# A change to a kernel

A Trainium2 kernel in Tile for eight cores. Each change is traced through the code before it is run; then its result is given, and at the end why.

## The inputs

From the reference program:

~~~python
kernel_name = 'mk_prb_d1_jaxref_r8_6bd542'
~~~

The reference program's inputs, by name, type and shape, before any split over the cores:

~~~text
L0_attn_x: bfloat16 [8, 512, 128]
L0_attn_delta: bfloat16 [128, 2, 1]
L0_attn_alpha: bfloat16 [128, 2, 1]
L0_attn_beta: bfloat16 [128, 2, 1]
L0_attn_gamma: bfloat16 [128, 2]
L0_attn_omega: bfloat16 [128]
L0_ffn_Wg: bfloat16 [4, 128, 4]
L0_ffn_bg: bfloat16 [4, 4]
L0_ffn_W1: bfloat16 [4, 128, 512]
L0_ffn_b1: bfloat16 [4, 512]
L0_ffn_W2: bfloat16 [4, 512, 128]
L0_ffn_b2: bfloat16 [4, 128]
~~~

## The kernel

This version passes the check below.

~~~python
from contextlib import ExitStack
import concourse.bass as bass
from concourse import mybir
from concourse.kernels.custom_comms.operand import get_peer_info
from concourse.libnrt import ArmIdentity
from concourse.masks import make_identity
BF = mybir.dt.bfloat16
F32 = mybir.dt.float32
ALU = mybir.AluOpType
ACTF = mybir.ActivationFunctionType
ENG = mybir.EngineType
P = 128
C = 4
E = 4
J = 4
R = 4
ORDER = (1, 2, 3, 0)
LASTE = ORDER[-1]
ARMS = 128
def input_shard_spec():
    return {"L0_attn_x": (("core_a", "core_b", "hbm"), None, None)}
def rank0_of(arm):
    base = arm.logical - arm.logical % 8
    for k in range(ARMS):
        a = ArmIdentity(k, n=ARMS)
        if a.logical == base:
            return a.pa
    raise AssertionError
def kernel(tc, ins, outs):
    nc = tc.nc
    out = outs[0]
    with ExitStack() as ctx:
        const = ctx.enter_context(tc.sbuf_pool(name="const", bufs=1))
        work = ctx.enter_context(tc.sbuf_pool(name="work", bufs=2))
        hpool = ctx.enter_context(tc.sbuf_pool(name="hpool", bufs=6))
        ps_h = ctx.enter_context(tc.psum_pool(name="ps_h", bufs=4))
        ps_y = ctx.enter_context(tc.psum_pool(name="ps_y", bufs=2))
        ps_c = ctx.enter_context(tc.psum_pool(name="ps_c", bufs=1))
        x_sb = const.tile([P, C, P], BF, name="x_sb")
        xin = ins["L0_attn_x"][0].rearrange("(p c) d -> p c d", c=C)
        w1 = const.tile([P, E, 512], BF, name="w1")
        w2 = const.tile([P, E, J, P], BF, name="w2")
        prm = const.tile([P, 9], BF, name="prm")
        b1 = const.tile([P, E, J], BF, name="b1")
        wg = const.tile([P, R, E], BF, name="wg")
        bgb = const.tile([P, R, E], BF, name="bgb")
        b2r = const.tile([P, P], BF, name="b2r")
        bd = const.tile([P, C, P], BF, name="bd")
        ident = const.tile([P, P], BF, name="ident")
        every = [const.tile([P, 7, 256], BF, name=f"every{h}") for h in range(2)]
        def load_w1(e):
            nc.sync.dma_start(w1[:, e, :], ins["L0_ffn_W1"][e])
        def load_w2(e):
            nc.sync.dma_start(w2[:, e], ins["L0_ffn_W2"][e].rearrange("(p j) h -> p j h", j=J))
        def load_w(e):
            load_w1(e)
            load_w2(e)
        nc.sync.dma_start(x_sb[:, 0:2, :], xin[:, 0:2, :])
        nc.sync.dma_start(x_sb[:, 2:4, :], xin[:, 2:4, :])
        load_w1(ORDER[0])
        nc.sync.dma_start(b1[:], ins["L0_ffn_b1"].rearrange("e (p j) -> p e j", j=J))
        nc.sync.dma_start(prm[:, 0:2], ins["L0_attn_delta"].rearrange("d n o -> d (n o)"))
        nc.sync.dma_start(prm[:, 2:4], ins["L0_attn_alpha"].rearrange("d n o -> d (n o)"))
        nc.sync.dma_start(wg[:], ins["L0_ffn_Wg"].rearrange("r h e -> h r e"))
        nc.sync.dma_start(bgb[:].rearrange("p r e -> p (r e)"), ins["L0_ffn_bg"].rearrange("(o r) e -> o (r e)", o=1).to_broadcast([P, R * E]))
        load_w2(ORDER[0])
        load_w(ORDER[1])
        nc.sync.dma_start(prm[:, 4:6], ins["L0_attn_beta"].rearrange("d n o -> d (n o)"))
        nc.sync.dma_start(prm[:, 6:8], ins["L0_attn_gamma"][:, :])
        nc.sync.dma_start(prm[:, 8:9], ins["L0_attn_omega"].rearrange("(d o) -> d o", o=1))
        warm = const.tile([P, P], BF, name="warm")
        nc.vector.memset(warm[:], 0.0)
        eps = const.tile([P, 1], F32, name="eps")
        nc.vector.memset(eps[:], 1e-5)
        nc.vector.memset(b2r[:], 0.0)
        make_identity(nc, ident[:])
        nc.vector.memset(every[0][:], 0.0)
        nc.gpsimd.memset(every[1][:], 0.0)
        nc.gpsimd.memset(bd[:], 0.0)
        sel = const.tile([P, P], BF, name="sel")
        nc.gpsimd.memset(sel[:], 0.0)
        for g in range(4):
            nc.gpsimd.memset(sel[32 * g : 32 * g + 1, :], 1.0)
        cwpad = const.tile([P, C, 32], BF, name="cwpad")
        nc.gpsimd.memset(cwpad[:], 0.0)
        for g in range(4):
            nc.sync.dma_start(b2r[32 * g : 32 * g + E, :], ins["L0_ffn_b2"][:, :])
        load_w(ORDER[2])
        load_w(ORDER[3])
        cc = ctx.enter_context(tc.collective(replica_groups=[list(range(8))], shared_outs=[every[0][:], every[1][:]], sems=2))
        b1f = const.tile([P, E, J], F32, name="b1f")
        curt = [ps_c.tile([P, 256], F32, name=f"curps{h}") for h in range(2)]
        curps = [t[:] for t in curt]
        base = const.tile([P, C, P], F32, name="base")
        xn = const.tile([P, C, P], BF, name="xn")
        q = const.tile([P, 2], F32, name="q")
        cf = const.tile([P, 3], F32, name="cf")
        sc = const.tile([P, 2, 512], BF, name="sc")
        xt = const.tile([P, P, C], BF, name="xt")
        xt2 = xt[:].rearrange("h p c -> h (p c)")
        ms = tc.manual_schedule(engines={ENG.PE, ENG.Activation, ENG.DVE})
        ctx.enter_context(ms)
        wps = ps_y.tile([P, 4, P], F32, name="wps", tag="y")
        for i in range(8):
            nc.tensor.matmul(wps[:], warm[:], warm[:].rearrange("p (o m) -> p o m", o=1).to_broadcast([P, 4, P]), start=(i == 0), stop=(i == 7), skip_group_check=True)
        gdum = work.tile([P, 1], F32, name="gdum")
        nc.scalar.activation(gdum[:], eps[:], ACTF.Abs_reciprocal_sqrt)
        st = work.tile([P, C, 6], F32, name="st")
        mv = work.tile([P, C, 2], F32, name="mv")
        rstd = work.tile([P, C], F32, name="rstd")
        for half in range(2):
            cs = (2 * half, 2 * half + 1)
            for c in cs:
                nc.vector.bn_stats(st[:, c, :], x_sb[:, c, :])
            for c in cs:
                nc.vector.bn_aggr(mv[:, c, :], st[:, c, :])
            nc.scalar.activation(rstd[:, cs[0] : cs[0] + 2], mv[:, cs[0] : cs[0] + 2, 1], ACTF.Abs_reciprocal_sqrt, bias=eps[:])
        nc.scalar.activation(gdum[:], eps[:], ACTF.Gelu_apprx_tanh)
        def emit_xn(c):
            nc.vector.tensor_scalar(xn[:, c, :], x_sb[:, c, :], mv[:, c, 0:1], rstd[:, c : c + 1], ALU.subtract, ALU.mult)
        curT = None
        def new_cur():
            nonlocal curT
            curT = work.tile([P, 512], BF, name="curT")
        def tr(src_c, half, first=False):
            for i in range(2):
                nc.tensor.matmul(curps[half][:, i * P : (i + 1) * P], src_c(2 * half + i), ident[:], start=(first and i == 0), stop=True, skip_group_check=True)
        def copy_cur(half):
            nc.vector.tensor_copy(curT[:, half * 256 : half * 256 + 256], curps[half])
        def finish_cur(k):
            r, e, j, half, _ = all_units[k]
            sm = [hpool.tile([P, P], BF, name=f"smq{i}") for i in range(2)]
            for i in range(2):
                cs = slice(i * P, i * P + P)
                nc.vector.tensor_tensor(sm[i][:], hmt[k][:, cs], cwb[r][:, half * 256 + i * P : half * 256 + i * P + P], ALU.mult)
            for i in range(2):
                nc.tensor.matmul(curps[half][:, i * P : i * P + P], w2[:, e, j, :], sm[i][:], start=False, stop=True, skip_group_check=True)
            return sm
        new_cur()
        for c in range(C):
            emit_xn(c)
        nc.vector.tensor_copy(b1f[:], b1[:])
        for half in range(2):
            tr(lambda c: xn[:, c, :], half, first=True)
            copy_cur(half)
        all_units = []
        first_e = [(f"F{h}{j}", j, i) for i, h in enumerate("AB") for j in range(J)]
        mid_e = [[(f"{n}{j}", j, None) for j in range(J)] for n in "MN"]
        last_e = [(f"L{h}{j}", j, i) for i, h in enumerate("AB") for j in range(J)]
        all_units = []
        start_e = [(f"F{h}{j}", j, i) for i, h in enumerate("AB") for j in (0, 1)] + [(f"F{j}", j, None) for j in (2, 3)]
        for r in range(R):
            zones = [first_e if r else start_e] + mid_e + [last_e]
            all_units += [(r, ORDER[z], j, half, lab) for z, zone in enumerate(zones) for lab, j, half in zone]
        hps = {}
        ytile = {}
        def cols(half):
            return slice(0, 512) if half is None else slice(half * 256, half * 256 + 256)
        def emit_w1(k):
            r, e, j, half, _ = all_units[k]
            t = ps_h.tile([P, 512], F32, name="h_ps", tag="h")
            n = 512 if half is None else 256
            nc.tensor.matmul(t[:, 0:n], w1[:, e, j::J], curT[:, cols(half)], start=True, stop=True)
            hps[k] = t
        hmt = {}
        cwb = {}
        def emit_act(k):
            r, e, j, half, _ = all_units[k]
            hm = hpool.tile([P, 512], BF, name="hm")
            n = 512 if half is None else 256
            nc.scalar.activation(hm[:, 0:n], hps.pop(k)[:, 0:n], ACTF.Gelu_apprx_tanh, bias=b1f[:, e, j : j + 1])
            hmt[k] = hm
        def emit_scale(k, eng):
            r, e, j, half, _ = all_units[k]
            sm = hpool.tile([P, 256], BF, name="sm")
            eng.tensor_tensor(sm[:], hmt[k][:, 0:256], cwb[r][:, cols(half)], ALU.mult)
            hmt[k] = sm
        def emit_w2(k):
            r, e, j, half, _ = all_units[k]
            hm = hmt[k]
            if e == LASTE and r < R - 1:
                nc.tensor.matmul(curps[half], w2[:, e, j, :], hm[:], start=False, stop=True, skip_group_check=True)
                return
            c0 = 2 * half if half else 0
            for c in range(c0, c0 + (4 if half is None else 2)):
                key = (r, e, c // 2 if e == LASTE else None)
                first = key not in ytile
                if first:
                    ytile[key] = ps_y.tile([P, C, P], F32, name="y_ps", tag="y")
                nc.tensor.matmul(ytile[key][:, c, :], hm[:, (c - c0) * P : (c - c0 + 1) * P], w2[:, e, j, :], start=first, stop=(j == J - 1), skip_group_check=True)
        lgps = {}
        def emit_logits(r, half):
            if half == 0:
                lgps[r] = ps_y.tile([P, C, E], F32, name="lg_ps", tag="y")
            for c in (2 * half, 2 * half + 1):
                nc.tensor.matmul(lgps[r][:, c, :], curT[:, c * P : (c + 1) * P], wg[:, r, :], start=(c == 0), stop=True, skip_group_check=True)
        gate = {}
        def emit_gate1(r):
            lg = work.tile([P, C, E], F32, name="lg")
            nc.vector.tensor_tensor(lg[:], lgps[r][:], bgb[:, r : r + 1, :].to_broadcast([P, C, E]), ALU.add)
            hi = work.tile([P, C, 2], F32, name="hi")
            lo = work.tile([P, C, 2], F32, name="lo")
            nc.vector.tensor_tensor(hi[:], lg[:, :, 0:2], lg[:, :, 2:4], ALU.max)
            nc.vector.tensor_tensor(lo[:], lg[:, :, 0:2], lg[:, :, 2:4], ALU.min)
            m = work.tile([P, C, 4], F32, name="m")
            nc.vector.tensor_tensor(m[:, :, 0], hi[:, :, 0], hi[:, :, 1], ALU.max)
            nc.vector.tensor_tensor(m[:, :, 1], hi[:, :, 0], hi[:, :, 1], ALU.min)
            nc.vector.tensor_tensor(m[:, :, 2], lo[:, :, 0], lo[:, :, 1], ALU.max)
            nc.vector.tensor_tensor(m[:, :, 1], m[:, :, 1], m[:, :, 2], ALU.max)
            nc.vector.tensor_tensor(m[:, :, 2], m[:, :, 0], m[:, :, 1], ALU.add)
            d = work.tile([P, C, E], F32, name="d")
            nc.vector.scalar_tensor_tensor(d[:], lg[:], 2.0, m[:, :, 2:3].to_broadcast([P, C, E]), ALU.mult, ALU.subtract)
            msk = work.tile([P, C, E], F32, name="msk")
            nc.vector.tensor_tensor(msk[:], lg[:], m[:, :, 1:2].to_broadcast([P, C, E]), ALU.is_ge)
            nc.vector.tensor_scalar(msk[:], msk[:], 0.5, None, ALU.mult)
            gate[r] = (d, msk)
        def emit_gate_act(r):
            d, msk = gate[r]
            t = work.tile([P, C, E], F32, name="t")
            nc.scalar.activation(t[:], d[:], ACTF.Tanh, scale=0.5)
            gate[r] = (t, msk)
        def emit_gate2(r):
            t, msk = gate[r]
            cw = work.tile([P, C, E], F32, name="cw")
            nc.vector.scalar_tensor_tensor(cwpad[:, :, 0:E], t[:], 1.0, msk[:], ALU.add, ALU.mult)
            nc.vector.scalar_tensor_tensor(cw[:], t[:], 1.0, msk[:], ALU.add, ALU.mult)
            gate[r] = cw
        def emit_bd():
            ct = work.tile([P, C, 32], BF, name="ct")
            nc.vector.transpose(ct[:], cwpad[:])
            for g in range(4):
                gs = slice(32 * g, 32 * g + 32)
                nc.gpsimd.tensor_copy(bd[gs, :, gs], ct[gs, :, :])
        def emit_b2(half):
            nc.tensor.matmul(curps[half], b2r[:], bd[:, 2 * half : 2 * half + 2, :], start=False, stop=True, skip_group_check=True)
        def emit_cwb(r):
            t = ps_y.tile([P, 512], F32, name="cb_ps", tag="y")
            nc.tensor.matmul(t[:], sel[:], bd[:].rearrange("p c n -> p (c n)"), start=True, stop=True)
            s_ = work.tile([P, 512], BF, name="cwb")
            nc.vector.tensor_copy(s_[:], t[:])
            cwb[r] = s_
        bz = {}
        def emit_curtok(c):
            if c == 0:
                bz[0] = ps_h.tile([P, C, P], F32, name="bz", tag="h")
            nc.tensor.matmul(bz[0][:, c, :], curT[:, c * P : (c + 1) * P], ident[:], start=(c == 0), stop=False, skip_group_check=True)
        def emit_bz():
            for c in range(C):
                nc.tensor.matmul(bz[0][:, c, :], g[:, c::C], ident[:], start=False, stop=False, skip_group_check=True)
                nc.tensor.matmul(bz[0][:, c, :], bd[:, c, :], b2r[:], start=False, stop=True, skip_group_check=True)
        prod = {}
        def emit_prod(r, e):
            y = ytile[(r, e, None)]
            pr = work.tile([P, C, P], BF, name=f"pr{e}")
            nc.vector.tensor_tensor(pr[:], y[:], gate[r][:, :, e : e + 1].to_broadcast([P, C, P]), ALU.mult)
            prod[(r, e)] = pr
        def emit_last_prod(r, half):
            e = ORDER[2]
            cs = slice(2 * half, 2 * half + 2)
            if half == 0:
                prod[(r, "n")] = work.tile([P, C, P], BF, name="prn")
            nc.vector.tensor_tensor(prod[(r, "n")][:, cs, :], ytile[(r, e, None)][:, cs, :], gate[r][:, cs, e : e + 1].to_broadcast([P, 2, P]), ALU.mult)
        def emit_add(r, a, b, name):
            s = work.tile([P, C, P], BF, name=name)
            nc.vector.tensor_tensor(s[:], a[:], b[:], ALU.add)
            return s
        S01 = {}
        sg = const.tile([P, 4], F32, name="sg")
        def attn_params():
            th = work.tile([P, 4], F32, name="th")
            nc.scalar.activation(th[:], prm[:, 0:4], ACTF.Tanh, scale=0.5)
            nc.gpsimd.tensor_scalar(sg[:], th[:], 0.5, 0.5, ALU.mult, ALU.add)
            nc.gpsimd.tensor_tensor(q[:], sg[:, 0:2], sg[:, 2:4], ALU.mult)
            nc.gpsimd.tensor_scalar(q[:], q[:], -1.0, 1.0, ALU.mult, ALU.add)
        def attn_coeffs():
            nc.gpsimd.tensor_tensor(cf[:, 0:2], sg[:, 0:2], prm[:, 4:6], ALU.mult)
            nc.gpsimd.tensor_tensor(cf[:, 0:2], cf[:, 0:2], prm[:, 6:8], ALU.mult)
            nc.gpsimd.tensor_scalar(cf[:, 0:2], cf[:, 0:2], 0.5 * (0.5**0.5), None, ALU.mult)
            nc.gpsimd.tensor_scalar(cf[:, 2:3], prm[:, 8:9], 0.5, None, ALU.mult)
        def attn_scan(n):
            nc.vector.tensor_tensor_scan(sc[:, n, :], q[:, n : n + 1].to_broadcast([P, 512]), xt2, 0.0, ALU.mult, ALU.add)
        u = const.tile([P, 512], F32, name="u")
        ua = const.tile([P, 512], F32, name="ua")
        tz = const.tile([P, 512], F32, name="tz")
        g = const.tile([P, 512], BF, name="g")
        def attn_u(n):
            if n == 0:
                nc.gpsimd.tensor_scalar(u[:], xt2, cf[:, 2:3], None, ALU.mult)
            nc.gpsimd.tensor_scalar(ua[:], sc[:, n, :], cf[:, n : n + 1], None, ALU.mult)
        def attn_uadd():
            nc.gpsimd.tensor_tensor(u[:], u[:], ua[:], ALU.add)
        def attn_tanh(h):
            cs = slice(256 * h, 256 * h + 256)
            nc.scalar.activation(tz[:, cs], u[:, cs], ACTF.Tanh)
        def attn_g(h):
            cs = slice(256 * h, 256 * h + 256)
            nc.gpsimd.tensor_scalar(tz[:, cs], tz[:, cs], 1.0, None, ALU.add)
            nc.gpsimd.tensor_tensor(g[:, cs], tz[:, cs], u[:, cs], ALU.mult)
        res = [const.tile([P, 2, P], BF, name=f"res{h}") for h in range(2)]
        def final_half(half):
            y = ytile[(R - 1, LASTE, half)]
            cw = gate[R - 1]
            for i in range(2):
                c = 2 * half + i
                nc.vector.scalar_tensor_tensor(res[half][:, i, :], y[:, c, :], cw[:, c, LASTE : LASTE + 1], base[:, c, :], ALU.mult, ALU.add)
        def acc_y(dst, src, e):
            y = ytile[(R - 1, e, None)]
            for c in range(C):
                nc.vector.scalar_tensor_tensor(dst[:, c, :], y[:, c, :], gate[R - 1][:, c, e : e + 1], src[:, c, :], ALU.mult, ALU.add)
        LA = 4
        attn_params()
        emit_w1(0)
        nc.gpsimd.tensor_copy(xt[:, :, 0:2], curT[:, 0:256].rearrange("h (c p) -> h p c", c=2))
        emit_w1(1)
        emit_logits(0, 0)
        emit_w1(2)
        emit_w1(3)
        emit_logits(0, 1)
        nc.gpsimd.tensor_copy(xt[:, :, 2:4], curT[:, 256:512].rearrange("h (c p) -> h p c", c=2))
        emit_gate1(0)
        NT = len(all_units)
        for k in range(NT):
            r, e, j, half, lab = all_units[k]
            last = r == R - 1
            emit_act(k)
            if r == 0 and lab == "M3":
                attn_coeffs()
            if lab == "M0":
                emit_gate_act(r)
                emit_gate2(r)
                emit_bd()
            if r in (1, 2) and lab == "LB3":
                attn_tanh(r - 1)
            if r in (2, 3) and lab == "FB3":
                attn_g(r - 2)
            if r == 0 and lab == "N1":
                attn_u(0)
                attn_uadd()
            if r == 1 and lab == "FB2":
                attn_u(1)
            if r == 1 and lab == "M2":
                attn_uadd()
            if last or lab[0] != "L":
                emit_w2(k)
                if lab == "N1" and not last:
                    emit_cwb(r)
                if k + LA < NT:
                    emit_w1(k + LA)
            else:
                s01 = S01[r]
                if lab == "LA0":
                    emit_last_prod(r, 0)
                prn = prod[(r, "n")]
                emit_scale(k, nc.gpsimd if j == 0 else nc.vector)
                if lab == "LA0":
                    emit_w1(k + LA)
                elif lab == "LA1":
                    emit_b2(0)
                    tr(lambda c: s01[:, c, :], 0)
                    emit_w1(k + LA)
                elif lab == "LA2":
                    emit_w1(k + LA)
                    tr(lambda c: prn[:, c, :], 0)
                    emit_w2(k - 2)
                elif lab == "LA3":
                    emit_w2(k - 2)
                    emit_last_prod(r, 1)
                    emit_w2(k - 1)
                    emit_w2(k)
                    emit_w1(k + LA)
                    new_cur()
                    copy_cur(0)
                elif lab == "LB0":
                    emit_b2(1)
                    tr(lambda c: s01[:, c, :], 1)
                    tr(lambda c: prn[:, c, :], 1)
                    emit_w1(k + LA)
                    emit_w1(k + LA + 1)
                    emit_w2(k)
                elif lab == "LB1":
                    emit_w2(k)
                elif lab == "LB2":
                    emit_w2(k)
                elif lab == "LB3":
                    emit_w2(k)
                    copy_cur(1)
                    emit_w1(k + LA - 1)
                    emit_w1(k + LA)
                    emit_logits(r + 1, 0)
            if lab == "FA0" and r > 0:
                emit_logits(r, 1)
                emit_gate1(r)
            if r < 2 and lab == "FB1":
                attn_scan(r)
            if lab == "M1":
                emit_prod(r, ORDER[0])
            if lab == "M3" and not last:
                emit_prod(r, ORDER[1])
                S01[r] = emit_add(r, prod[(r, ORDER[0])], prod[(r, ORDER[1])], "s01")
            if last:
                if lab == "M1":
                    nc.vector.tensor_tensor(base[:], x_sb[:], prod[(r, ORDER[0])][:], ALU.add)
                if lab == "M2":
                    for c in range(C):
                        emit_curtok(c)
                    emit_bz()
                if lab == "M3":
                    acc = work.tile([P, C, P], F32, name="acc")
                    nc.vector.tensor_tensor(acc[:], bz[0][:], base[:], ALU.add)
                    acc_y(acc, acc, ORDER[1])
                if lab == "N3":
                    acc_y(base, acc, ORDER[2])
                if lab == "LA3":
                    final_half(0)
                if lab == "LB3":
                    final_half(1)
        for arm in tc.SwitchCoreId([ENG.Pool], n=ARMS):
            rank = arm.logical % 8
            root = rank0_of(arm)
            if rank == 0:
                cc.wait_entry_barrier(synchronizes=[])
                for h in range(2):
                    cc.wait_inc(cc.sems[h], 2 * sum(bin(m).count("1") for m in masks_to(arm)), acquire=[every[h][:]])
            else:
                info = get_peer_info(arm.pa, root)
                for h, i in ((0, 0), (0, 1), (1, 0), (1, 1)):
                    cc.remote_dma(every[h][:, rank - 1, i * P : i * P + P], res[h][:, i, :], remote_sem=cc.sems[h], pid=info.peer_pid, routing_id=info.peer_routing_id, dma_engine_mask=info.peer_dma_mask)
        outv = out.rearrange("b (p c) d -> p b (c d)", c=C)
        for h in range(2):
            cs = slice(h * 256, h * 256 + 256)
            nc.scalar.dma_start(outv[:, 0, cs], res[h][:].rearrange("p c h -> p (c h)"))
            nc.sync.dma_start(outv[:, 1:8, cs], every[h][:])
def masks_to(root_arm):
    res = []
    for k in range(ARMS):
        a = ArmIdentity(k, n=ARMS)
        if a.logical // 8 == root_arm.logical // 8 and a.logical % 8:
            res.append(get_peer_info(a.pa, root_arm.pa).peer_dma_mask)
    assert len(res) == 7
    return res
~~~

## The check

Each version is built for the chip and then run in the instruction-level simulator with its race detector on. The run must end, and the outputs must be finite and agree with the reference within bounds. A version can fail by a data race, a semaphore race, a deadlock, NaN or inf, wrong values, a read of memory that it has not written, or a refusal by the build. The simulator fills memory that was never written with NaN and refuses most reads of bytes that still belong to an earlier tile. Tile gives a tile its slot at its first write; tiles of one tag take their slots in the order in which the code first writes them, while other ready work may be reordered; a deadlock over slots is found when the kernel is built.

## Change 1, to the kernel above

~~~diff
--- before.py
+++ after.py
@@ -283,12 +283,14 @@
         ua = const.tile([P, 512], F32, name="ua")
         tz = const.tile([P, 512], F32, name="tz")
         g = const.tile([P, 512], BF, name="g")
-        def attn_u(n):
-            if n == 0:
-                nc.gpsimd.tensor_scalar(u[:], xt2, cf[:, 2:3], None, ALU.mult)
-            nc.gpsimd.tensor_scalar(ua[:], sc[:, n, :], cf[:, n : n + 1], None, ALU.mult)
-        def attn_uadd():
-            nc.gpsimd.tensor_tensor(u[:], u[:], ua[:], ALU.add)
+        def attn_u0():
+            nc.gpsimd.tensor_scalar(u[:], xt2, cf[:, 2:3], None, ALU.mult)
+        def attn_term(n, h):
+            cs = slice(256 * h, 256 * h + 256)
+            nc.gpsimd.tensor_scalar(ua[:, cs], sc[:, n, cs], cf[:, n : n + 1], None, ALU.mult)
+        def attn_uadd(h):
+            cs = slice(256 * h, 256 * h + 256)
+            nc.gpsimd.tensor_tensor(u[:, cs], u[:, cs], ua[:, cs], ALU.add)
         def attn_tanh(h):
             cs = slice(256 * h, 256 * h + 256)
             nc.scalar.activation(tz[:, cs], u[:, cs], ACTF.Tanh)
@@ -333,13 +335,16 @@
                 attn_tanh(r - 1)
             if r in (2, 3) and lab == "FB3":
                 attn_g(r - 2)
-            if r == 0 and lab == "N1":
-                attn_u(0)
-                attn_uadd()
-            if r == 1 and lab == "FB2":
-                attn_u(1)
-            if r == 1 and lab == "M2":
-                attn_uadd()
+            if r == 0 and lab == "M0":
+                attn_u0()
+            if r == 1 and lab == "FA0":
+                for h in range(2):
+                    attn_term(0, h)
+                    attn_uadd(h)
+            if r == 1 and lab == "M0":
+                attn_term(1, 0)
+                attn_uadd(0)
+                attn_term(1, 1)
             if last or lab[0] != "L":
                 emit_w2(k)
                 if lab == "N1" and not last:
@@ -348,6 +353,8 @@
                     emit_w1(k + LA)
             else:
                 s01 = S01[r]
+                if r == 1 and lab == "LB1":
+                    attn_uadd(1)
                 if lab == "LA0":
                     emit_last_prod(r, 0)
                 prn = prod[(r, "n")]
~~~

### Trace

1. The diff, hunk by hunk.
 - Hunk 1 replaces `attn_u(n)` and `attn_uadd()`. `attn_u0()` writes all of `u` from `xt2` and `cf[:, 2:3]`. `attn_term(n, h)` writes `ua[:, cs]` from `sc[:, n, cs]` and `cf[:, n : n + 1]`. `attn_uadd(h)` updates `u[:, cs]`. `cs` is 256 columns. All run on GpSimd in SBUF.
 - Hunk 2 moves the calls: `attn_u0()` to r=0 M0; term 0 and its two adds to r=1 FA0; `attn_term(1, 0)`, `attn_uadd(0)`, `attn_term(1, 1)` to r=1 M0.
 - Hunk 3 puts `attn_uadd(1)` at r=1 LB1, in the `else` branch.
 - No PSUM bank, semaphore, pool tag or tile shape changes.

2. Unit order. For r=0 the zones are `[start_e] + mid_e + [last_e]`. `start_e` gives FA0, FA1, FB0, FB1, F2, F3, so k=0..5. `mid_e` gives M0..M3 at k=6..9 and N0..N3 at k=10..13. `last_e` gives eight L units at k=14..21. For r=1, `first_e` gives FA0..FA3 and FB0..FB3 at k=22..29, M0 is k=30, N3 is k=37, LA0 is k=38 and LB3 is k=45. Every label tested in the new conditions exists: M0 at k=6, FA0 at k=22, M0 at k=30 and LB1 at k=43. Each is met once for its r.

3. Operands of `attn_u0()` at k=6: who writes them? `xt2` is a view of `xt`. Its column pairs are written by `nc.gpsimd.tensor_copy(xt[:, :, 0:2], ...)` and `nc.gpsimd.tensor_copy(xt[:, :, 2:4], ...)`, both emitted before the loop. That operand closes.

4. The second operand is `cf[:, 2:3]`. Is it written by k=6? `cf = const.tile([P, 3], F32, name="cf")` only declares the tile. The sole writers of `cf` are in `attn_coeffs()`: columns 0:2 are written by the first `tensor_tensor`, column 2 by `nc.gpsimd.tensor_scalar(cf[:, 2:3], prm[:, 8:9], 0.5, None, ALU.mult)`. `attn_params()`, called before the loop, writes `th`, `sg` and `q`, not `cf`. No memset or DMA names `cf`.

5. Where is `attn_coeffs()` called? The only call is `if r == 0 and lab == "M3":`, which is k=9. The diff leaves that line untouched. In the earlier version the first reader was `attn_u(0)` at N1, k=11, two units after the writer. In the changed version the first reader is at k=6, three units ahead of it.

6. Could the scheduler move the writer ahead of the reader? Dependencies are tracked from accesses in the order the code makes them. A read traced at k=6 followed by a write traced at k=9 of the same bytes is a write-after-read: the write has to wait for the read, so reordering cannot put the coefficient first. GpSimd is outside the `manual_schedule` set {PE, Activation, DVE}, so other ready work may move, but this pair keeps its order. Also, `cf` gets its slot at its first write, so at k=6 it has had no write and holds no valid bytes. The read meets unwritten memory on every schedule.

7. What would follow if the read were allowed? Unwritten SBUF is NaN. `u = xt2 * NaN` would be NaN in all 512 columns, then pass through `attn_uadd`, `attn_tanh`, `attn_g` and `emit_bz` into the output. That is the later symptom; the read at k=6 is the earlier event.

8. Is the first term safe? At k=22 `attn_term(0, h)` reads `sc[:, 0, cs]`, written by `attn_scan(0)` at r=0 FB1 (k=3), which exists in `start_e`. It reads `cf[:, 0:1]`, written at k=9. `ua` halves are written before each `attn_uadd(h)`. The adds are read-modify-writes of `u` on the engine that wrote `u`. The Trainium skill's GPSIMD page says consecutive Pool instructions are no barrier between cores, but each core keeps its own 16 partitions and all these operands start at partition 0, so no core reads another's share. This part closes.

9. Is the second term safe? `attn_scan(1)` is at r=1 FB1 (k=27), before k=30, so `sc[:, 1, cs]` is written. `attn_term(1, 0)` overwrites `ua[:, 0:256]` after `attn_uadd(0)` of k=22 has consumed it; `attn_term(1, 1)` overwrites the other half likewise. The add for half 1 waits until k=43, and nothing rewrites `ua[:, 256:512]` in between.

10. Does the late add miss its reader? `attn_tanh(0)` at r=1 LB3 (k=45) reads `u[:, 0:256]`, complete since k=30. `attn_tanh(1)` at r=2 LB3 reads `u[:, 256:512]`, complete at k=43. `attn_g(0)` comes at r=2 FB3 and `attn_g(1)` at r=3 FB3. Every term is added exactly once per half: term 0 twice over two halves, term 1 likewise. The sum would equal the old one if its seed were right.

11. The `else` placement: at k=43, r=1 is not `R - 1` and LB1 begins with L, so the branch runs. `s01 = S01[r]` is already set at M3. No PSUM operand reaches GpSimd in the new lines, and the slices are plain fp32 or bf16 at element-aligned columns.

12. Weighing. The split into halves, the slots and the later placements all close. One fault remains and does not depend on the schedule: `attn_u0()` at k=6 reads `cf[:, 2:3]`, first written at k=9. The forecast is a refusal of a read of never-written memory; NaN in the output is the second-ranked form of the same fault.

Verdict before the run: it reads memory that it has not written, or goes out of bounds (chance of passing: 2 in 100).

### Result

The version read memory that it had not written, or went out of bounds.

~~~text
concourse.bass_interp.WorkerFailure: Worker process crashed during simulation: 1 (exit code 1), 2 (exit code 1), 3 (exit code 1), 4 (exit code 1), 5 (exit code 1), 6 (exit code 1), 7 (exit code 1), 8 (exit code 1)
Worker 1 raised RuntimeError: Attempt to read data for sbuf tensor cf_175 (id: 26) accessed memory that's uninitialized
(The other workers' errors are in this exception's `raised`, and on stderr.)
~~~

## Trying a fix

Steps 4 to 6 found it: worker 1's cf_175 is `cf`, whose column 2 `attn_u0()` reads at k=6, before `attn_coeffs()` writes it at k=9. The repair moves that call to r=0 M0, ahead of the read, and keeps `attn_u0()` where the change put it.

~~~diff
--- before.py
+++ after.py
@@ -326,5 +326,5 @@
             last = r == R - 1
             emit_act(k)
-            if r == 0 and lab == "M3":
+            if r == 0 and lab == "M0":
                 attn_coeffs()
             if lab == "M0":
~~~

At k=6 `attn_coeffs()` now writes all three columns of `cf` before `attn_u0()` reads column 2. Its inputs are ready in code order: `sg` from `attn_params()` and `prm` columns 4 to 8 from loads before the loop. No tile is added and no tag changes. GpSimd may wait for those loads ahead of `emit_bd()`, but they depend on nothing later. The split adds cover each half once, so a pass is likely. Chance of passing: 95 in 100.

The patched version passed the check.

The run confirms that writing `cf` ahead of `attn_u0()` removes the refused read, and that the moved calls pass with it; the patched version was not run on a chip. The patch cures the fault and keeps every line of the change. It gives up the later place of the `attn_coeffs()` call, which now comes ahead of `emit_bd()` in code order. Another place, not run, would be directly after `attn_params()`, before the loop.

## Why change 1 failed

Tile takes dependencies in the order of the code, so a read never waits for a write that the code makes later; the check's stated rule then refuses the read of unwritten memory. Before the change the first reader was `attn_u(0)` at r=0 N1, k=11, behind the call at M3. A chip would likely give wrong values (not run): by the code, `u` would be `xt2` scaled by leftover SBUF bytes and carried through `attn_tanh` and `attn_g` into the output.

The trace in hindsight. The forecast was right, and steps 4 to 6 decided it. The patched version leaves the calls that the change moved in place, and its pass supports steps 8 to 11 in the simulator only.

To carry over. When a change moves a reader of a tile to an earlier place in the code, find the lines that write the bytes it reads and see that they still come first in the order of the code, also within one unit.
